# Earlier Wo loads on their own semaphores, a reordered load queue, and a shorter run of product steps before the attention loop

A Trainium2 kernel in raw Bass, reviewed for correctness before it was run.

## The reference

~~~python
import numpy as np
import jax
import jax.numpy as jnp
def _softmax(x, axis=-1):
    return jax.nn.softmax(x, axis=axis)
def _gelu(x):
    return jax.nn.gelu(x, approximate=True)
def _silu(x):
    return jax.nn.silu(x)
def _sigmoid(x):
    return jax.nn.sigmoid(x)
def _layernorm(x, axis=-1, eps=1e-05):
    m = jnp.mean(x, axis=axis, keepdims=True)
    v = jnp.var(x, axis=axis, keepdims=True)
    return (x - m) / jnp.sqrt(v + eps)
def _scatter_add(tgt, idx, src, axis=0):
    return tgt.at[idx].add(src)
def _segment_sum(src, seg, n):
    return jax.ops.segment_sum(src, seg, n)
kernel_name = 'mk_decoder_postln_d1_seqx_r8_7aa371'
def setup_inputs(seed: int=0):
    np.random.seed(seed)
    _w = jnp.asarray
    def _rec_inputs():
        import jax
        import jax.numpy as jnp
        _rk = jax.random.key(seed)
        x = -0.0002928 + 1 * jax.random.normal(jax.random.fold_in(_rk, 1), (2, 256, 256), jnp.float32)
        _lenS = 256 - jax.random.randint(jax.random.fold_in(_rk, 7), (2,), 0, max(1, 256 // 4) + 1, jnp.int32)
        _lenS2 = 512 - jax.random.randint(jax.random.fold_in(_rk, 8), (2,), 0, max(1, 512 // 4) + 1, jnp.int32)
        _ctx_512P = jax.random.normal(jax.random.fold_in(_rk, 11), (2, 16, 64), jnp.float32)
        _ctx_512c = jax.random.dirichlet(jax.random.fold_in(_rk, 511), 0.3 * jnp.ones((16,), jnp.float32), (2, 512))
        _ctx_512t = jnp.einsum('bsk,bkd->bsd', _ctx_512c, _ctx_512P)
        _ctx_512t = _ctx_512t * jax.lax.rsqrt(jnp.mean(jnp.square(_ctx_512t)) + 1e-12) * 0.953939
        ctx_512 = 0.000227908 + 0.99994 * (_ctx_512t + 0.3 * jax.random.normal(jax.random.fold_in(_rk, 611), (2, 512, 64), jnp.float32))
        return (x, ctx_512)
    x, ctx_512 = _rec_inputs()
    def _L0_attn_setup():
        import jax, jax.numpy as jnp
        import numpy as np
        import math
        H = 256
        NH = 16
        HD = H // NH
        LAT = 64
        B, S = (2, 256)
        ROPE_DIM = H // 4
        def _rope_cos_sin(seq_len, dim, base=10000.0):
            inv_freq = 1.0 / base ** (jnp.arange(0, dim, 2, dtype=jnp.float32) / dim)
            t = jnp.arange(seq_len, dtype=jnp.float32)
            freqs = jnp.outer(t, inv_freq)
            emb = jnp.concatenate([freqs, freqs], -1)
            return (jnp.cos(emb), jnp.sin(emb))
        def _apply_rotary(x, cos, sin):
            h = x.shape[-1] // 2
            x1, x2 = (x[..., :h], x[..., h:])
            return jnp.concatenate([x1 * cos - x2 * sin, x1 * sin + x2 * cos], -1)
        key = jax.random.key(seed)
        ks = jax.random.split(key, 8)
        def lin(k, out_d, in_d):
            k1, k2 = jax.random.split(k)
            return (jax.random.normal(k1, (out_d, in_d), jnp.float32) * 0.02, jax.random.normal(k2, (out_d,), jnp.float32) * 0.02)
        Wq_down, bq_down = lin(ks[0], LAT, H)
        Wkv_down, bkv_down = lin(ks[1], LAT, H)
        Wq_up, bq_up = lin(ks[2], H // 2, LAT)
        Wk_up, bk_up = lin(ks[3], H // 2, LAT)
        Wv_up, bv_up = lin(ks[4], H, LAT)
        Wo, bo = lin(ks[5], H, H)
        hidden_states = jax.random.normal(ks[6], (B, S, H), jnp.float32)
        return dict(hidden_states=hidden_states, Wq_down=Wq_down, bq_down=bq_down, Wkv_down=Wkv_down, bkv_down=bkv_down, Wq_up=Wq_up, bq_up=bq_up, Wk_up=Wk_up, bk_up=bk_up, Wv_up=Wv_up, bv_up=bv_up, Wo=Wo, bo=bo)
    _L0_attn_all = _L0_attn_setup()
    _L0_attn_in = {k: v for k, v in _L0_attn_all.items() if k in ('Wq_down', 'bq_down', 'Wkv_down', 'bkv_down', 'Wq_up', 'bq_up', 'Wk_up', 'bk_up', 'Wv_up', 'bv_up', 'Wo', 'bo')}
    del _L0_attn_all
    def _L0_xattn_setup():
        import jax, jax.numpy as jnp
        import numpy as np
        B, S, L = (2, 128, 128)
        DIM_Q, H, K, D_C, D_CQ, R = (256, 16, 128, 64, 192, 64)
        def _rope_tables(seq_len, dim, dtype):
            inv_freq = 1.0 / 10000.0 ** (jnp.arange(0, dim, 2, dtype=dtype) / dim)
            t = jnp.arange(seq_len, dtype=dtype)
            freqs = t[:, None] * inv_freq[None, :]
            sin = jnp.repeat(jnp.sin(freqs), 2, axis=-1)
            cos = jnp.repeat(jnp.cos(freqs), 2, axis=-1)
            return (sin, cos)
        def _rotate_half(x):
            h = x.shape[-1] // 2
            return jnp.concatenate([-x[..., h:], x[..., :h]], axis=-1)
        key = jax.random.key(seed)
        ks = jax.random.split(key, 8)
        s_in = 1.0 / np.sqrt(DIM_Q)
        s_k = 1.0 / np.sqrt(K)
        s_cq = 1.0 / np.sqrt(D_CQ)
        s_c = 1.0 / np.sqrt(D_C)
        return {'hidden_q': jax.random.normal(ks[0], (B, S, DIM_Q), jnp.float32), 'kv_c': jax.random.normal(ks[1], (B, L, D_C), jnp.float32), 'Wq': jax.random.normal(ks[2], (H * K, DIM_Q), jnp.float32) * s_in, 'w_kc_q': jax.random.normal(ks[3], (H, K, D_CQ), jnp.float32) * s_k, 'w_kc_kv': jax.random.normal(ks[4], (H, K, D_C), jnp.float32) * s_k, 'W_qr': jax.random.normal(ks[5], (H, D_CQ, R), jnp.float32) * s_cq / np.sqrt(R), 'W_kr': jax.random.normal(ks[6], (H, D_C, R), jnp.float32) * s_c, 'Wo': jax.random.normal(ks[7], (DIM_Q, H * K), jnp.float32) * s_k}
    _L0_xattn_all = _L0_xattn_setup()
    _L0_xattn_in = {k: v for k, v in _L0_xattn_all.items() if k in ('Wq', 'w_kc_q', 'w_kc_kv', 'W_qr', 'W_kr', 'Wo')}
    del _L0_xattn_all
    def _L0_ffn_setup():
        import jax, jax.numpy as jnp
        import numpy as np
        NUM_EXPERTS = 8
        TOP_K = 2
        ROUTE_SCALE = 1.0
        DIM = 256
        HIDDEN = 128
        BATCH, SEQ = (4, 64)
        def _moe(x, gate, expert_bias, w1, w2, w3, shared_w1, shared_w2, shared_w3):
            bs, slen, dim = x.shape
            xt = x.reshape(-1, dim)
            scores = jax.nn.sigmoid((xt @ gate.T).astype(jnp.float32))
            _, sel = jax.lax.top_k(scores + expert_bias[None, :], TOP_K)
            top_scores = jnp.take_along_axis(scores, sel, axis=1) * ROUTE_SCALE
            flat_sel = sel.reshape(-1)
            order = jnp.argsort(flat_sel, stable=True)
            scores_sorted = top_scores.reshape(-1)[order]
            token_idx = order // TOP_K
            expert_ids = flat_sel[order]
            routed = xt[token_idx]
            routed = (routed.astype(jnp.float32) * scores_sorted[:, None]).astype(x.dtype)
            xb = routed.astype(jnp.bfloat16)
            out_r = jnp.zeros_like(routed)
            for e in range(NUM_EXPERTS):
                w1e = w1[e].astype(jnp.bfloat16)
                w2e = w2[e].astype(jnp.bfloat16)
                w3e = w3[e].astype(jnp.bfloat16)
                h = jax.nn.silu(xb @ w1e.T) * (xb @ w3e.T)
                oe = (h @ w2e.T).astype(routed.dtype)
                out_r = out_r + jnp.where((expert_ids == e)[:, None], oe, 0.0)
            hs = jax.nn.silu(xt @ shared_w1.T) * (xt @ shared_w3.T)
            out = hs @ shared_w2.T
            out = out.at[token_idx].add(out_r)
            return out.reshape(bs, slen, dim)
        key = jax.random.key(seed)
        ks = jax.random.split(key, 9)
        s = 0.02
        return {'x': jax.random.normal(ks[0], (BATCH, SEQ, DIM), jnp.float32), 'gate': jax.random.normal(ks[1], (NUM_EXPERTS, DIM), jnp.float32) * s, 'expert_bias': jnp.zeros((NUM_EXPERTS,), jnp.float32), 'w1': jax.random.normal(ks[2], (NUM_EXPERTS, HIDDEN, DIM), jnp.float32) * s, 'w2': jax.random.normal(ks[3], (NUM_EXPERTS, DIM, HIDDEN), jnp.float32) * s, 'w3': jax.random.normal(ks[4], (NUM_EXPERTS, HIDDEN, DIM), jnp.float32) * s, 'shared_w1': jax.random.normal(ks[5], (HIDDEN, DIM), jnp.float32) * s, 'shared_w2': jax.random.normal(ks[6], (DIM, HIDDEN), jnp.float32) * s, 'shared_w3': jax.random.normal(ks[7], (HIDDEN, DIM), jnp.float32) * s}
    _L0_ffn_all = _L0_ffn_setup()
    _L0_ffn_in = {k: v for k, v in _L0_ffn_all.items() if k in ('gate', 'expert_bias', 'w1', 'w2', 'w3', 'shared_w1', 'shared_w2', 'shared_w3')}
    del _L0_ffn_all
    return {'x': x, 'ctx_512': ctx_512, 'L0_attn_Wq_down': _L0_attn_in['Wq_down'], 'L0_attn_bq_down': _L0_attn_in['bq_down'], 'L0_attn_Wkv_down': _L0_attn_in['Wkv_down'], 'L0_attn_bkv_down': _L0_attn_in['bkv_down'], 'L0_attn_Wq_up': _L0_attn_in['Wq_up'], 'L0_attn_bq_up': _L0_attn_in['bq_up'], 'L0_attn_Wk_up': _L0_attn_in['Wk_up'], 'L0_attn_bk_up': _L0_attn_in['bk_up'], 'L0_attn_Wv_up': _L0_attn_in['Wv_up'], 'L0_attn_bv_up': _L0_attn_in['bv_up'], 'L0_attn_Wo': _L0_attn_in['Wo'], 'L0_attn_bo': _L0_attn_in['bo'], 'L0_xattn_Wq': _L0_xattn_in['Wq'], 'L0_xattn_w_kc_q': _L0_xattn_in['w_kc_q'], 'L0_xattn_w_kc_kv': _L0_xattn_in['w_kc_kv'], 'L0_xattn_W_qr': _L0_xattn_in['W_qr'], 'L0_xattn_W_kr': _L0_xattn_in['W_kr'], 'L0_xattn_Wo': _L0_xattn_in['Wo'], 'L0_ffn_gate': _L0_ffn_in['gate'], 'L0_ffn_expert_bias': _L0_ffn_in['expert_bias'], 'L0_ffn_w1': _L0_ffn_in['w1'], 'L0_ffn_w2': _L0_ffn_in['w2'], 'L0_ffn_w3': _L0_ffn_in['w3'], 'L0_ffn_shared_w1': _L0_ffn_in['shared_w1'], 'L0_ffn_shared_w2': _L0_ffn_in['shared_w2'], 'L0_ffn_shared_w3': _L0_ffn_in['shared_w3']}
def reference(x, ctx_512, L0_attn_Wq_down, L0_attn_bq_down, L0_attn_Wkv_down, L0_attn_bkv_down, L0_attn_Wq_up, L0_attn_bq_up, L0_attn_Wk_up, L0_attn_bk_up, L0_attn_Wv_up, L0_attn_bv_up, L0_attn_Wo, L0_attn_bo, L0_xattn_Wq, L0_xattn_w_kc_q, L0_xattn_w_kc_kv, L0_xattn_W_qr, L0_xattn_W_kr, L0_xattn_Wo, L0_ffn_gate, L0_ffn_expert_bias, L0_ffn_w1, L0_ffn_w2, L0_ffn_w3, L0_ffn_shared_w1, L0_ffn_shared_w2, L0_ffn_shared_w3):
    import jax
    import jax.numpy as jnp
    def _L0_attn_ref(hidden_states, Wq_down, bq_down, Wkv_down, bkv_down, Wq_up, bq_up, Wk_up, bk_up, Wv_up, bv_up, Wo, bo):
        import jax, jax.numpy as jnp
        import numpy as np
        import math
        H = 256
        NH = 16
        HD = H // NH
        LAT = 64
        B, S = (2, 256)
        ROPE_DIM = H // 4
        def _rope_cos_sin(seq_len, dim, base=10000.0):
            inv_freq = 1.0 / base ** (jnp.arange(0, dim, 2, dtype=jnp.float32) / dim)
            t = jnp.arange(seq_len, dtype=jnp.float32)
            freqs = jnp.outer(t, inv_freq)
            emb = jnp.concatenate([freqs, freqs], -1)
            return (jnp.cos(emb), jnp.sin(emb))
        def _apply_rotary(x, cos, sin):
            h = x.shape[-1] // 2
            x1, x2 = (x[..., :h], x[..., h:])
            return jnp.concatenate([x1 * cos - x2 * sin, x1 * sin + x2 * cos], -1)
        bsz, seq, _ = hidden_states.shape
        q_lat = hidden_states @ Wq_down.T + bq_down
        kv_lat = hidden_states @ Wkv_down.T + bkv_down
        cos, sin = _rope_cos_sin(seq, ROPE_DIM)
        q_half = q_lat @ Wq_up.T + bq_up
        q = jnp.concatenate([q_half, _apply_rotary(q_half, cos, sin)], -1)
        k_half = kv_lat @ Wk_up.T + bk_up
        k = jnp.concatenate([k_half, _apply_rotary(k_half, cos, sin)], -1)
        v = kv_lat @ Wv_up.T + bv_up
        q = q.reshape(bsz, seq, NH, HD).transpose(0, 2, 1, 3)
        k = k.reshape(bsz, seq, NH, HD).transpose(0, 2, 1, 3)
        v = v.reshape(bsz, seq, NH, HD).transpose(0, 2, 1, 3)
        scores = jnp.einsum('bhqd,bhkd->bhqk', q, k) / math.sqrt(HD)
        attn = jax.nn.softmax(scores, axis=-1)
        out = jnp.einsum('bhqk,bhkd->bhqd', attn, v)
        out = out.transpose(0, 2, 1, 3).reshape(bsz, seq, H)
        return out @ Wo.T + bo
    def _L0_xattn_ref(hidden_q, kv_c, Wq, w_kc_q, w_kc_kv, W_qr, W_kr, Wo):
        import jax, jax.numpy as jnp
        import numpy as np
        B, S, L = (2, 128, 128)
        DIM_Q, H, K, D_C, D_CQ, R = (256, 16, 128, 64, 192, 64)
        def _rope_tables(seq_len, dim, dtype):
            inv_freq = 1.0 / 10000.0 ** (jnp.arange(0, dim, 2, dtype=dtype) / dim)
            t = jnp.arange(seq_len, dtype=dtype)
            freqs = t[:, None] * inv_freq[None, :]
            sin = jnp.repeat(jnp.sin(freqs), 2, axis=-1)
            cos = jnp.repeat(jnp.cos(freqs), 2, axis=-1)
            return (sin, cos)
        def _rotate_half(x):
            h = x.shape[-1] // 2
            return jnp.concatenate([-x[..., h:], x[..., :h]], axis=-1)
        b, s, _ = hidden_q.shape
        l = kv_c.shape[1]
        q_hk = (hidden_q @ Wq.T).reshape(b, s, H, K)
        q_big = jnp.einsum('bshk,hkq->bshq', q_hk, w_kc_q)
        sin, cos = _rope_tables(l, D_C, kv_c.dtype)
        kv_rope = kv_c * cos[None] + _rotate_half(kv_c) * sin[None]
        q_r = jnp.einsum('bshq,hqr->bhsr', q_big, W_qr)
        k_r = jnp.einsum('bld,hdr->bhlr', kv_rope, W_kr)
        scores = jnp.einsum('bhsr,bhlr->bhsl', q_r, k_r)
        attn = jax.nn.softmax(scores, axis=-1)
        ctx_c = jnp.einsum('bhsl,bld->bhsd', attn, kv_rope)
        ctx_lat = jnp.einsum('bhsd,hkd->bshk', ctx_c, w_kc_kv)
        out = ctx_lat.reshape(b, s, H * K) @ Wo.T
        return out
    def _L0_ffn_ref(x, gate, expert_bias, w1, w2, w3, shared_w1, shared_w2, shared_w3):
        import jax, jax.numpy as jnp
        import numpy as np
        NUM_EXPERTS = 8
        TOP_K = 2
        ROUTE_SCALE = 1.0
        DIM = 256
        HIDDEN = 128
        BATCH, SEQ = (4, 64)
        def _moe(x, gate, expert_bias, w1, w2, w3, shared_w1, shared_w2, shared_w3):
            bs, slen, dim = x.shape
            xt = x.reshape(-1, dim)
            scores = jax.nn.sigmoid((xt @ gate.T).astype(jnp.float32))
            _, sel = jax.lax.top_k(scores + expert_bias[None, :], TOP_K)
            top_scores = jnp.take_along_axis(scores, sel, axis=1) * ROUTE_SCALE
            flat_sel = sel.reshape(-1)
            order = jnp.argsort(flat_sel, stable=True)
            scores_sorted = top_scores.reshape(-1)[order]
            token_idx = order // TOP_K
            expert_ids = flat_sel[order]
            routed = xt[token_idx]
            routed = (routed.astype(jnp.float32) * scores_sorted[:, None]).astype(x.dtype)
            xb = routed.astype(jnp.bfloat16)
            out_r = jnp.zeros_like(routed)
            for e in range(NUM_EXPERTS):
                w1e = w1[e].astype(jnp.bfloat16)
                w2e = w2[e].astype(jnp.bfloat16)
                w3e = w3[e].astype(jnp.bfloat16)
                h = jax.nn.silu(xb @ w1e.T) * (xb @ w3e.T)
                oe = (h @ w2e.T).astype(routed.dtype)
                out_r = out_r + jnp.where((expert_ids == e)[:, None], oe, 0.0)
            hs = jax.nn.silu(xt @ shared_w1.T) * (xt @ shared_w3.T)
            out = hs @ shared_w2.T
            out = out.at[token_idx].add(out_r)
            return out.reshape(bs, slen, dim)
        return _moe(x, gate, expert_bias, w1, w2, w3, shared_w1, shared_w2, shared_w3)
    x = _layernorm(x + _L0_attn_ref(x, L0_attn_Wq_down, L0_attn_bq_down, L0_attn_Wkv_down, L0_attn_bkv_down, L0_attn_Wq_up, L0_attn_bq_up, L0_attn_Wk_up, L0_attn_bk_up, L0_attn_Wv_up, L0_attn_bv_up, L0_attn_Wo, L0_attn_bo), axis=-1)
    x = _layernorm(x + _L0_xattn_ref(x, ctx_512, L0_xattn_Wq, L0_xattn_w_kc_q, L0_xattn_w_kc_kv, L0_xattn_W_qr, L0_xattn_W_kr, L0_xattn_Wo), axis=-1)
    x = _layernorm(x + _L0_ffn_ref(x, L0_ffn_gate, L0_ffn_expert_bias, L0_ffn_w1, L0_ffn_w2, L0_ffn_w3, L0_ffn_shared_w1, L0_ffn_shared_w2, L0_ffn_shared_w3), axis=-1)
    return x
_drawn_inputs = setup_inputs
def setup_inputs(seed=0):
    import zlib
    import numpy as np
    out = dict(_drawn_inputs(seed))
    spreads = {'L0_ffn_expert_bias': (0.0, 0.8)}
    factors = {'L0_attn_Wq_down': 8.0,
     'L0_attn_bq_down': 8.0,
     'L0_attn_Wkv_down': 8.0,
     'L0_attn_bkv_down': 8.0,
     'L0_attn_Wq_up': 8.0,
     'L0_attn_bq_up': 8.0,
     'L0_attn_Wk_up': 8.0,
     'L0_attn_bk_up': 8.0,
     'L0_attn_Wv_up': 8.0,
     'L0_attn_bv_up': 8.0,
     'L0_attn_Wo': 8.0,
     'L0_attn_bo': 18.75,
     'L0_ffn_gate': 8.0,
     'L0_ffn_w1': 8.0,
     'L0_ffn_w2': 8.0,
     'L0_ffn_w3': 8.0,
     'L0_ffn_shared_w1': 5.152,
     'L0_ffn_shared_w2': 5.145,
     'L0_ffn_shared_w3': 5.128}
    for name, (base, spread) in spreads.items():
        noise = np.random.default_rng([zlib.crc32(name.encode()), seed]).standard_normal(out[name].shape)
        drawn = base * np.exp(spread * noise) if base else spread * noise
        out[name] = jnp.asarray(drawn.astype(out[name].dtype))
    for name, factor in factors.items():
        out[name] = (out[name] * factor).astype(out[name].dtype)
    return out
~~~

## The kernel before

This version passed the check below.

Parts that the change does not touch are left out, as marked.

~~~python
from contextlib import ExitStack
import concourse.bass as bass
from concourse import mybir
F32 = mybir.dt.float32
F32R = mybir.dt.float32r
BF16 = mybir.dt.bfloat16
ACT = mybir.ActivationFunctionType
ALU = mybir.AluOpType
AX = mybir.AxisListType
P = 128
D = 256
T = 512
NT = T // P
SEQ = 256
NH = 16
HD = 16
NQUAD = NH // 4
NPAIR = NH // 2
LK = 512
DC = 64
NKC = LK // P
NE = 8
EPS = 1e-5
KROWS = 3 * HD
NUNIT = 2 * NPAIR
NGRP = 2 * NQUAD
ALAG = 3
LAG = 2
NQ = 2 * LAG + 1
def decoder_layer(nc, x, ctx, Wq_down, bq_down, Wkv_down, bkv_down, Wq_up, bq_up, Wk_up, bk_up, Wv_up,
# ... lines 31 to 33 left out
    with stack:
        def sb(name, shape, dt=F32, scope=stack):
            return scope.enter_context(nc.sbuf_tensor(name, shape, dt))
        def sem(name):
            return stack.enter_context(nc.semaphore(name))
# ... lines 39 to 64 left out
        KA = sb("KA", [P, 2 * LK], F32R)
        KB = sb("KB", [DC + 4, 2 * LK], F32R)
# ... lines 67 to 77 left out
        CT = sb("CT", [P, NQUAD, T], scope=early)
        CN = sb("CN", [P, NQUAD, T], scope=early)
# ... lines 80 to 91 left out
        wqr1 = sb("wqr1", [P, NPAIR, DC], scope=early)
        wo = sb("wo", [P, 2, NH * P], scope=early)
        wckv = sb("wckv", [P, NH, DC], scope=early)
        C_sb = sb("C_sb", [P, 3, D], scope=early)
# ... lines 96 to 99 left out
        kv_scope = ExitStack()
        kv_raw = sb("kv_raw", [P, 2 * NKC, DC], scope=kv_scope)
        kvc_sb = sb("kvc_sb", [P, NKC, DC], scope=kv_scope)
        kvs_sb = sb("kvs_sb", [P, NKC, DC], scope=kv_scope)
        kv_tmp = sb("kv_tmp", [P, 2 * NKC, DC], scope=kv_scope)
        kv_scope.close()
        QS = sb("QS", [P, NPAIR, T], F32R, scope=early)
        KS = sb("KS", [P, NPAIR, T], F32R, scope=early)
        wkr = sb("wkr", [P, NPAIR, P], scope=early)
        bo_row = sb("bo_row", [P, D], scope=early)
        bv_row = sb("bv_row", [P, D], scope=early)
        bias_d = sb("bias_d", [P, 1], scope=early)
        bias_u = sb("bias_u", [P, 4], scope=early)
        early.close()
        late = ExitStack()
        ctxn = sb("ctxn", [P, NPAIR, T], scope=late)
        x2 = sb("x2", [P, NT, D], scope=late)
        x2T = sb("x2T", [P, 2, T], scope=late)
        y = sb("y", [P, NT, D], scope=late)
        xe = sb("xe", [P, 2, NE, 2, SEQ], BF16, scope=late)
        xs = sb("xs", [P, NE, 2, D], BF16, scope=late)
        sil = sb("sil", [P, 3, SEQ], scope=late)
        hid = sb("hid", [P, 3, SEQ], BF16, scope=late)
        hsh = sb("hsh", [P, 2, SEQ], scope=late)
        w2T = sb("w2T", [P, NE, D], BF16, scope=late)
        QA = sb("QA", [P, NQ, 2, SEQ], F32R, scope=late)
        QB = sb("QB", [DC + 4, NQ, 2, SEQ], F32R, scope=late)
        xmneg = sb("xmneg", [P, 4, 2, 2], scope=late)
        xmhi = sb("xmhi", [P, 4, 2, 2], F32R, scope=late)
        xmsplit = sb("xmsplit", [P, 4, 2, 2, 2], scope=late)
        psums = sb("psums", [P, 2, 512], scope=late)
        xrcp = sb("xrcp", [P, 2, SEQ], scope=late)
        w1n = sb("w1n", [P, NE, D], BF16, scope=late)
        w3n = sb("w3n", [P, NE, D], BF16, scope=late)
        w2n = sb("w2n", [P, 2, NE, P], BF16, scope=late)
        w13T = sb("w13T", [P, NE, 2, 2, P], BF16, scope=late)
        sw13n = sb("sw13n", [P, 2, D], scope=late)
        sw2n = sb("sw2n", [P, 2, P], scope=late)
        sw13T = sb("sw13T", [P, 2, 2, P], scope=late)
        sw2T = sb("sw2T", [P, D], scope=late)
        gate_n = sb("gate_n", [NE, D], scope=late)
        gateT = sb("gateT", [P, 2, NE], scope=late)
        ebias = sb("ebias", [P, NE], scope=late)
        before = sb("before", [P, NE, NE], scope=late)
        gexp = sb("gexp", [P, NT, NE], scope=late)
        gsc = sb("gsc", [P, 4, NT, NE], scope=late)
        cmp = sb("cmp", [P, NT, NE, 2, NE], scope=late)
        late.close()
        ps = stack.enter_context(nc.psum_tensor("ps", [P, 8, 512], F32))
        ld_x = sem("ld_x")
        ld_down = sem("ld_down")
        ld_up = sem("ld_up")
        ld_wos = sem("ld_wos")
        ld_bias = sem("ld_bias")
        ld_rope = sem("ld_rope")
        ld_bv = sem("ld_bv")
        ld_bo = sem("ld_bo")
        ld_kv = sem("ld_kv")
        ld_wkr = sem("ld_wkr")
        ld_wc = [sem(f"ld_wc{g}") for g in range(4)]
        ld_wg = [sem(f"ld_wg{g}") for g in range(4)]
        consts = sem("consts")
        mask_set = sem("mask_set")
        zeros_ready = sem("zeros_ready")
        ones_ready = sem("ones_ready")
        xT_ps = sem("xT_ps")
        xT_act = sem("xT_act")
        xT_dve = sem("xT_dve")
        wd_ps = sem("wd_ps")
        wd_sb = sem("wd_sb")
        wu_ps = sem("wu_ps")
        wu_sb = sem("wu_sb")
        wop_pad = sem("wop_pad")
        wop_ps = sem("wop_ps")
        wop_sb = sem("wop_sb")
        wkr_ps = sem("wkr_ps")
        wkr_sb = sem("wkr_sb")
        lat_ps = sem("lat_ps")
        lat_sb = sem("lat_sb")
        up_ps = sem("up_ps")
        half_sb = sem("half_sb")
        rot_tmp = sem("rot_tmp")
        rot_sb = sem("rot_sb")
        v_ps = sem("v_ps")
        v_sb = sem("v_sb")
        v_init = sem("v_init")
        hi_sb = sem("hi_sb")
        lo_sb = sem("lo_sb")
        scratch_w = [sem(f"scratch_w{h}") for h in range(2)]
        stack_ld = [sem(f"stack_ld{h}") for h in range(2)]
        max_ps = sem("max_ps")
        max_sb = sem("max_sb")
        mhi_sb = sem("mhi_sb")
        msplit_sb = sem("msplit_sb")
        mT_ps = sem("mT_ps")
        mT_sb = sem("mT_sb")
        m_ld = [sem(f"m_ld{i}") for i in range(NGRP)]
        exp_ps = sem("exp_ps")
        exp_sb = sem("exp_sb")
        pv_done = sem("pv_done")
        ct_sb = sem("ct_sb")
        sum_ps = sem("sum_ps")
        rcp_sb = sem("rcp_sb")
        cn_sb = sem("cn_sb")
        C_ps = sem("C_ps")
        C_out = sem("C_out")
        D_ps = sem("D_ps")
        D_out = sem("D_out")
        M_ps = sem("M_ps")
        M_out = sem("M_out")
        WoT_ps = sem("WoT_ps")
        WoT_out = sem("WoT_out")
        U_ps = sem("U_ps")
        U_out = sem("U_out")
        kv_rot = sem("kv_rot")
        kvT_ps = sem("kvT_ps")
        kvT_sb = sem("kvT_sb")
        kvT_lo = sem("kvT_lo")
        xbo = sem("xbo")
        proj_ps = [sem(f"proj_ps{k}") for k in range(2)]
        r_sb = [sem(f"r_sb{k}") for k in range(3)]
        st_sb = [sem(f"st_sb{k}") for k in range(3)]
        mv_sb = [sem(f"mv_sb{k}") for k in range(3)]
        ve_sb = [sem(f"ve_sb{k}") for k in range(3)]
        rstd_sb = [sem(f"rstd_sb{k}") for k in range(3)]
        norm_sb = [sem(f"norm_sb{k}") for k in range(3)]
        nT_ps = [sem(f"nT_ps{k}") for k in range(2)]
        nT_sb = [sem(f"nT_sb{k}") for k in range(2)]
        q_ps = sem("q_ps")
        qhi_sb = sem("qhi_sb")
        qlo_sb = sem("qlo_sb")
        xmax_ps = sem("xmax_ps")
        xmax_sb = sem("xmax_sb")
        xmhi_sb = sem("xmhi_sb")
        xmsplit_sb = sem("xmsplit_sb")
        xmT_ps = sem("xmT_ps")
        xm_sb = sem("xm_sb")
        xexp_ps = sem("xexp_ps")
        xexp_sb = sem("xexp_sb")
        xadd_sb = sem("xadd_sb")
        xlast_sb = sem("xlast_sb")
        xsum_done = sem("xsum_done")
        xpv_done = sem("xpv_done")
        xrcp_sb = sem("xrcp_sb")
        ctxn_sb = sem("ctxn_sb")
        ld_moe = sem("ld_moe")
        ld_sh = sem("ld_sh")
        ew_ps = sem("ew_ps")
        ew_sb = sem("ew_sb")
        shw_ps = sem("shw_ps")
        shw_sb = sem("shw_sb")
        const2 = sem("const2")
        gate_ps = sem("gate_ps")
        gexp_sb = sem("gexp_sb")
        route = [sem(f"route{b}") for b in range(2)]
        xs_sb = sem("xs_sb")
        xeT_ps = sem("xeT_ps")
        xe_sb = sem("xe_sb")
        up_done = sem("up_done")
        sil_sb = sem("sil_sb")
        hid_sb = sem("hid_sb")
        down_done = sem("down_done")
        stored = sem("stored")
        scratch = nc.dram_tensor("head_scratch", [2, 2, NPAIR, 2 * HD, T], F32, kind="Internal").ap()
        block = stack.enter_context(nc.Block())
        x_rows = x.rearrange("b (u p) d -> p (b u) d", p=P)
        wo_view = xWo.rearrange("(c p) n -> p c n", p=P)
        @block.sync
        def _(sp):
            sp.dma_start(x_nat[:], x_rows).then_inc(ld_x, 16)
            sp.dma_start(wd_nat[0:DC, :], Wkv_down).then_inc(ld_down, 16)
            sp.dma_start(wd_nat[DC:P, :], Wq_down).then_inc(ld_down, 16)
            sp.dma_start(wu_nat[:, 0:DC], Wk_up).then_inc(ld_up, 16)
            sp.dma_start(wu_nat[:, DC:P], Wq_up).then_inc(ld_up, 16)
            sp.dma_start(wv_nat[:], Wv_up.rearrange("(c p) l -> p c l", p=P)).then_inc(ld_up, 16)
            bd = bkv_down.rearrange("(p a) -> p a", a=1)
            sp.dma_start(bias_d[0:DC, :], bd).then_inc(ld_bias, 16)
            sp.dma_start(bias_d[DC:P, :], bq_down.rearrange("(p a) -> p a", a=1)).then_inc(ld_bias, 16)
            def products_1(g):
                hs = slice(4 * g, 4 * g + 4)
                sp.dma_start(wq[:, hs, :], xWq.rearrange("(h k) i -> k h i", k=P)[:, hs, :]).then_inc(ld_wc[g], 16)
                sp.dma_start(wcq[:, hs, :], w_kc_q.rearrange("h k q -> k h q")[:, hs, :]).then_inc(ld_wc[g], 16)
            def products_2(g):
                hs, pairs = slice(4 * g, 4 * g + 4), slice(2 * g, 2 * g + 2)
                sp.dma_start(wo[:, :, 512 * g:512 * g + 512], wo_view[:, :, 512 * g:512 * g + 512]).then_inc(ld_wg[g], 16)
                sp.dma_start(wqr0[:, hs, :], W_qr[hs, 0:P, :].rearrange("h q r -> q h r")).then_inc(ld_wg[g], 16)
                qr = W_qr[:, P:192, :].rearrange("(p two) q r -> two q p r", two=2)
                for k in range(2):
                    sp.dma_start(wqr1[DC * k:DC * k + DC, pairs, :], qr[k][:, pairs, :]).then_inc(ld_wg[g], 16)
                sp.dma_start(wckv[:, hs, :], w_kc_kv.rearrange("h k d -> k h d")[:, hs, :]).then_inc(ld_wg[g], 16)
            for k, bias in enumerate([bk_up, bq_up]):
                v = bias.rearrange("(p a) -> p a", a=1)
                sp.dma_start(bias_u[:, 2 * k:2 * k + 1], v).then_inc(ld_bias, 16)
                sp.dma_start(bias_u[0:DC, 2 * k + 1:2 * k + 2], v[DC:P]).then_inc(ld_bias, 16)
                sp.dma_start(bias_u[DC:P, 2 * k + 1:2 * k + 2], v[0:DC]).then_inc(ld_bias, 16)
            sp.dma_start(rs[:], rope_s).then_inc(ld_rope, 16)
            sp.dma_start(rc[:], rope_c).then_inc(ld_rope, 16)
            products_1(0)
            sp.dma_start(bv_row[:], bv_up.rearrange("(a n) -> a n", a=1).broadcast_to([P, D])).then_inc(ld_bv, 16)
            products_2(0)
            def heads_out(half):
                for kq in range(2):
                    sp.wait_ge(hi_sb, 2 * half + kq + 1)
                    sp.dma_start(scratch[half, kq, :, 0:HD, :], dhi[:, kq, half, :].bitcast(F32)).then_inc(scratch_w[half], 16)
                    sp.wait_ge(lo_sb, 2 * half + kq + 1)
                    sp.dma_start(scratch[half, kq, :, HD:, :], dlo[:, kq, half, :].bitcast(F32)).then_inc(scratch_w[half], 16)
            def heads_in(half):
                sp.wait_ge(scratch_w[half], 64)
                if half == 0:
                    sp.wait_ge(ones_ready, 1)
                    sp.wait_ge(kv_rot, 10)
                for par in range(2):
                    k_rows, q_rows = (scratch[half, kq].rearrange("(p two) r t -> two r p t", two=2)[par] for kq in range(2))
                    r0, slots = 64 * par, slice(4 * half, 4 * half + 4)
                    for dst, src in [(KS[r0:r0 + HD], k_rows[0:HD]), (KS[r0 + HD:r0 + KROWS], k_rows),
                                     (QS[r0:r0 + 2 * HD], q_rows), (QS[r0 + 2 * HD:r0 + KROWS], q_rows[0:HD])]:
                        sp.dma_start(dst[:, slots, :].bitcast(F32), src).then_inc(stack_ld[half], 16)
            heads_out(0)
            heads_out(1)
            heads_in(0)
            sp.wait_ge(zeros_ready, 1)
            kr = W_kr.rearrange("(p two) d r -> two d p r", two=2)
            sp.dma_start(wkr[0:DC, :, 0:DC], kr[0]).then_inc(ld_wkr, 16)
            sp.dma_start(wkr[DC:P, :, DC:P], kr[1]).then_inc(ld_wkr, 16)
            heads_in(1)
            sp.dma_start(wos_nat[:], Wo.rearrange("(c p) n -> p c n", p=P)).then_inc(ld_wos, 16)
            sp.dma_start(bo_row[:], bo.rearrange("(a n) -> a n", a=1).broadcast_to([P, D])).then_inc(ld_bo, 16)
            products_1(1)
            products_2(1)
            for i in range(NGRP):
                b, g = i // NQUAD, i % NQUAD
                if i in (1, 3):
                    products_1(2 + i // 2)
                    products_2(2 + i // 2)
                sp.wait_ge(mT_sb, i + 1)
                for hh in range(4):
                    h = 4 * g + hh
                    r0 = 64 * (h % 2) + KROWS
                    sp.dma_start(QS[r0:r0 + 2, h // 2, b * SEQ:(b + 1) * SEQ].bitcast(F32),
                                 mT[2 * hh:2 * hh + 2, i % 2, :].bitcast(F32)).then_inc(m_ld[i], 16)
            sp.wait_ge(M_out, NPAIR)
            sp.wait_ge(U_out, NPAIR)
            sp.wait_ge(exp_sb, 4 * NGRP)
            sp.dma_start(sw13n[:, 0, :], sw1).then_inc(ld_sh, 16)
            sp.dma_start(sw13n[:, 1, :], sw3).then_inc(ld_sh, 16)
            sp.dma_start(sw2n[:], sw2.rearrange("(c p) h -> p c h", p=P)).then_inc(ld_sh, 16)
            sp.dma_start(gate_n[:], gate).then_inc(ld_sh, 16)
            sp.dma_start(ebias[:], expert_bias.rearrange("(a e) -> a e", a=1).broadcast_to([P, NE])).then_inc(ld_sh, 16)
            out_rows = out.rearrange("b (u p) d -> p (b u) d", p=P)
            for t in range(NT):
                sp.wait_ge(norm_sb[2], t + 1)
                sp.dma_start(out_rows[:, t, :], y[:, t, :]).then_inc(stored, 16)
            sp.wait_ge(stored, 16 * NT)
        @block.gpsimd
        def _(pool):
            g = nc.gpsimd
            pool.dma_start(kv_raw[:], ctx.rearrange("b (j p) c -> p (b j) c", p=P)).then_inc(ld_kv, 16)
            pool.dma_start(kvc_sb[:], kv_c).then_inc(ld_kv, 16)
            pool.dma_start(kvs_sb[:], kv_s).then_inc(ld_kv, 16)
            g.memset(ident[:], 0.0).then_inc(consts, 1)
            pool.wait_ge(consts, 1)
            g.affine_select(out=ident[:], in_=ident[:], pattern=[[-1, P]], compare_op=ALU.not_equal, fill=1.0,
                            base=0, channel_multiplier=1).then_inc(consts, 1)
            g.memset(wkr[:], 0.0).then_inc(zeros_ready, 1)
            g.memset(ones64[:], 1.0).then_inc(consts, 1)
            g.memset(eps_col[:], EPS).then_inc(consts, 1)
            g.memset(mhalf[:], -0.5).then_inc(consts, 1)
            g.memset(own_rows[:], 1.0).then_inc(mask_set, 1)
            pool.wait_ge(mask_set, 1)
            g.affine_select(out=own_rows[:], in_=own_rows[:], pattern=[[-2, 2]], compare_op=ALU.is_ge, fill=0.0,
                            base=0, channel_multiplier=1).then_inc(mask_set, 1)
            pool.wait_ge(mask_set, 2)
            g.affine_select(out=own_rows[:], in_=own_rows[:], pattern=[[2, 2]], compare_op=ALU.is_ge, fill=0.0,
                            base=1, channel_multiplier=-1).then_inc(mask_set, 1)
            g.tensor_copy(identb[:], ident[:]).then_inc(consts, 1)
            pool.wait_ge(ld_kv, 48)
            for b in range(2):
                bs = slice(NKC * b, NKC * b + NKC)
                H = DC // 2
                g.tensor_tensor(kv_tmp[:, bs, 0:H], kv_raw[:, bs, H:DC], kvs_sb[:, :, 0:H], ALU.mult).then_inc(kv_rot, 1)
                g.tensor_tensor(kv_tmp[:, bs, H:DC], kv_raw[:, bs, 0:H], kvs_sb[:, :, H:DC], ALU.mult).then_inc(kv_rot, 1)
                g.tensor_tensor(kv_dup[:, bs, 0, :], kv_raw[:, bs, :], kvc_sb[:], ALU.mult).then_inc(kv_rot, 1)
                pool.wait_ge(kv_rot, 5 * b + 3)
                g.tensor_tensor(kv_dup[:, bs, 0, :], kv_dup[:, bs, 0, :], kv_tmp[:, bs, :], ALU.add).then_inc(kv_rot, 1)
                pool.wait_ge(kv_rot, 5 * b + 4)
                g.tensor_copy(kv_dup[:, bs, 1, :], kv_dup[:, bs, 0, :]).then_inc(kv_rot, 1)
            g.memset(V1[:], 0.0).then_inc(v_init, 1)
            g.memset(WoP_nat[:], 0.0).then_inc(v_init, 1)
            pool.wait_ge(v_init, 2)
            g.memset(V1[:, :, :, HD:HD + 1], 1.0).then_inc(v_init, 1)
            pool.wait_ge(ld_wos, 16)
            for c in range(2):
                g.tensor_copy(WoP_nat[:, c, :, 0:HD],
                              wos_nat[:, c, :].rearrange("p (h r) -> p h r", r=HD)).then_inc(wop_pad, 1)
            g.memset(sel[:], 0.0).then_inc(consts, 1)
            pool.wait_ge(consts, 7)
            g.affine_select(out=sel[:].rearrange("p (g r) -> p g r", g=4), in_=sel[:].rearrange("p (g r) -> p g r", g=4),
                            pattern=[[-32, 4], [0, 32]], compare_op=ALU.not_equal, fill=1.0,
                            base=-HD, channel_multiplier=1).then_inc(consts, 1)
            pool.wait_ge(ld_bo, 16)
            pool.wait_ge(xT_ps, 2)
            for t in range(NT):
                g.tensor_tensor(x_nat[:, t, :], x_nat[:, t, :], bo_row[:], ALU.add).then_inc(xbo, 1)
            def reciprocal_root(k, t):
                pool.wait_ge(mv_sb[k], t + 1)
                g.tensor_tensor(rstd[:, k, t, 0:1], mv[:, k, t, 1:2], eps_col[:], ALU.add).then_inc(ve_sb[k], 1)
                pool.wait_ge(ve_sb[k], t + 1)
                g.tensor_tensor(rstd[:, k, t, 1:2], rstd[:, k, t, 0:1], mhalf[:], ALU.pow).then_inc(rstd_sb[k], 1)
            pool.wait_ge(consts, 8)
            for t in range(2):
                reciprocal_root(0, t)
            pool.wait_ge(exp_sb, 4 * NGRP)
            pool.wait_ge(M_out, NPAIR)
            pool.wait_ge(U_out, NPAIR)
            pool.dma_start(w1n[:], w1.rearrange("e h i -> h e i")).then_inc(ld_moe, 16)
            pool.dma_start(w3n[:], w3.rearrange("e h i -> h e i")).then_inc(ld_moe, 16)
            for c in range(2):
                pool.dma_start(w2n[:, c, :, :], w2[:, c * P:(c + 1) * P, :].rearrange("e p h -> p e h")).then_inc(ld_moe, 16)
            g.memset(before[:], 1.0).then_inc(const2, 1)
            pool.wait_ge(const2, 1)
            g.affine_select(out=before[:], in_=before[:], pattern=[[1, NE], [-1, NE]], compare_op=ALU.is_gt, fill=0.0,
                            base=0, channel_multiplier=0).then_inc(const2, 1)
            for n in range(NUNIT + LAG - 1):
                m = n - LAG
                if m >= 0:
                    s = m % 2
                    pool.wait_ge(xexp_sb, NKC * m + 2)
                    if m >= 2:
                        pool.wait_ge(xsum_done, m - 1)
                    g.tensor_tensor(psums[:, s, :], probs[:, s, 0, :], probs[:, s, 1, :], ALU.add).then_inc(xadd_sb, 1)
                    for kc in range(2, NKC):
                        pool.wait_ge(xexp_sb, NKC * m + kc + 1)
                        pool.wait_ge(xadd_sb, 3 * m + kc - 1)
                        g.tensor_tensor(psums[:, s, :], psums[:, s, :], probs[:, s, kc, :], ALU.add).then_inc(xadd_sb, 1)
                if n in (3, 4):
                    reciprocal_root(0, n - 1)
                if n == NPAIR + LAG + 2:
                    reciprocal_root(1, 0)
                if n == NPAIR + LAG + 3:
                    reciprocal_root(1, 1)
            reciprocal_root(1, 2)
            reciprocal_root(1, 3)
            for t in range(NT):
                reciprocal_root(2, t)
        STEPS = 5
        PRE = 5
        def up_bank(q):
            return 4 + q % 3
        def scaled_bank(q):
            return (6, 7)[q % 2] if q < NE else (7, 1)[q % 2]
        def v_bank(t):
            return (4, 0)[t // 2]
        def query_bank(n):
            return 5 if n == 1 else 6
        @block.tensor
        def _(pe):
            def bank(k):
                return ps[:, k, :]
            pe.wait_ge(consts, 2)
            pe.wait_ge(ld_x, 16)
            for c in range(2):
                for t in range(NT):
                    mm = pe.transpose(ps[:, c, t * P:(t + 1) * P], x_nat[:, t, c * P:(c + 1) * P], ident[:])
                mm.then_inc(xT_ps, 1)
            pe.wait_ge(ld_down, 32)
            for c in range(2):
                mm = pe.transpose(ps[:, 2, c * P:(c + 1) * P], wd_nat[:, c * P:(c + 1) * P], ident[:])
            mm.then_inc(wd_ps, 1)
            pe.wait_ge(ld_up, 48)
            pe.transpose(ps[:, 3, 0:P], wu_nat[:], ident[:])
            for c in range(2):
                mm = pe.transpose(ps[0:DC, 3, P + c * P:2 * P + c * P], wv_nat[:, c, :], ident[:])
            mm.then_inc(wu_ps, 1)
            pe.wait_ge(wd_sb, 1)
            pe.wait_ge(xT_act, 1)
            pe.wait_ge(xT_dve, 1)
            for c in range(2):
                mm = pe.matmul(bank(6), WdT[:, c, :], xT[:, c, :], start=(c == 0), stop=(c == 1))
            mm.then_inc(lat_ps, 1)
            pe.wait_ge(wu_sb, 2)
            pe.wait_ge(lat_sb, 1)
            for kq in range(2):
                rows = slice(DC * kq, DC * kq + DC)
                pe.matmul(bank(2 * kq), WuT[rows, :], lat[rows, :], start=True, stop=True).then_inc(up_ps, 1)
                for s in range(2):
                    mm = pe.matmul(ps[DC * s:DC * s + DC, 2 * kq + 1, :], WuT[rows, DC * (1 - s):DC * (1 - s) + DC],
                                   lat[rows, :], start=True, stop=True)
                mm.then_inc(up_ps, 1)
            pe.wait_ge(half_sb, 1)
            for t in range(NT):
                mm = pe.matmul(ps[:, v_bank(t), (t % 2) * D:(t % 2) * D + D], lat[0:DC, t * P:(t + 1) * P], WvT[:],
                               start=True, stop=True)
            mm.then_inc(v_ps, 1)
            def attn_max(i, j):
                b, g = i // NQUAD, i % NQUAD
                t, hp = 2 * b + j // 2, j % 2
                n = 4 * i + j
                if n == 0:
                    pe.wait_ge(kvT_sb, 2)
                    pe.wait_ge(kvT_lo, 1)
                if j == 0 and i < NQUAD and g % 2 == 0:
                    pe.wait_ge(stack_ld[g // 2], 8 * 16)
                if n >= 2:
                    pe.wait_ge(max_sb, n - 1)
                for k in range(2):
                    h = 4 * g + hp + 2 * k
# ... lines 506 to 509 left out
            def attn_maxT(i):
                pe.wait_ge(msplit_sb, i + 1)
                pe.wait_ge(WoT_out, sum(1 for k in range(min(PRE + 4 * i + 6, STEPS * NPAIR)) if k % STEPS == 1))
                for u in range(2):
                    mm = pe.transpose(ps[0:8, 7, u * P:(u + 1) * P],
# ... lines 515 to 539 left out
                        mm = pe.matmul(ps[32 * hh:32 * hh + 32, 4, 0:SEQ], V1[:, 2 * b + kc, 4 * g + hh, :],
                                       probs[:, i % 2, hh, kc * SEQ:(kc + 1) * SEQ], start=(kc == 0), stop=(kc == 1),
                                       tile_position=(0, 32 * hh))
                mm.then_inc(pv_done, 1)
            def attn_sum(i):
                b, g = i // NQUAD, i % NQUAD
                if i == 0:
                    pe.wait_ge(consts, 8)
                pe.wait_ge(ct_sb, i + 1)
                pe.matmul(ps[:, 4, SEQ:2 * SEQ], sel[:], CT[:, g, b * SEQ:(b + 1) * SEQ], start=True, stop=True).then_inc(sum_ps, 1)
            def attn_proj(t, o, gs):
                pe.wait_ge(cn_sb, NQUAD * (t // 2 + 1))
                for g in gs:
                    mm = pe.matmul(o, CN[:, g, t * P:(t + 1) * P], WoPT[:, g, :], start=(g == 0), stop=(g == NQUAD - 1))
                if NQUAD - 1 in gs:
                    mm.then_inc(proj_ps[0], 1)
            def normed_T(k, src, t, bank_no):
                pe.wait_ge(norm_sb[k], t + 1)
                for c in range(2):
                    mm = pe.transpose(ps[:, bank_no, c * P:(c + 1) * P], src[:, t, c * P:(c + 1) * P], ident[:])
                mm.then_inc(nT_ps[k], 1)
            def context_T():
                pe.wait_ge(kv_rot, 10)
                pe.wait_ge(v_sb, 2)
                pe.wait_ge(half_sb, 1)
                pe.wait_ge(rot_tmp, 2)
                for j in range(2 * NKC):
                    mm = pe.transpose(ps[:, j // NKC, (j % NKC) * P:(j % NKC + 1) * P],
                                      kv_dup[:, j, :, :].rearrange("p s d -> p (s d)"), ident[:])
                mm.then_inc(kvT_ps, 1)
            def wkr_T():
                pe.wait_ge(ld_wkr, 32)
                pe.wait_ge(half_sb, 2)
                pe.wait_ge(rot_tmp, 4)
                for p in range(NPAIR):
                    mm = pe.transpose(ps[:, 2 + p // 4, (p % 4) * P:(p % 4 + 1) * P], wkr[:, p, :], ident[:])
                mm.then_inc(wkr_ps, 1)
            def padded_wo_T():
                pe.wait_ge(wkr_sb, 1)
                pe.wait_ge(wop_pad, 2)
                for g in range(4):
                    for c in range(2):
                        mm = pe.transpose(ps[:, 2 + g // 2, (g % 2) * D + c * P:(g % 2) * D + (c + 1) * P],
                                          WoP_nat[:, c, 4 * g:4 * g + 4, :].rearrange("p h r -> p (h r)"), ident[:])
                mm.then_inc(wop_ps, 1)
            def step_C(p):
                if p % 2 == 0:
                    pe.wait_ge(ld_wc[p // 2], 32)
                if p >= 1:
                    pe.wait_ge(M_out, p)
                    pe.wait_ge(U_out, p)
                    pe.wait_ge(D_out, p)
                for k in range(2):
                    pe.matmul(ps[:, 5, k * D:(k + 1) * D], wcq[:, 2 * p + k, 0:P], wq[:, 2 * p + k, :], start=True, stop=True)
                for k in range(2):
                    mm = pe.matmul(ps[DC * k:DC * k + DC, 6, 0:D], wcq[:, 2 * p + k, P:192], wq[:, 2 * p + k, :],
                                   start=True, stop=True)
                mm.then_inc(C_ps, 1)
            def step_WoT(p):
                if p % 2 == 0:
                    pe.wait_ge(ld_wg[p // 2], 80)
                if p >= 1:
                    pe.wait_ge(WoT_out, p)
                if STEPS * p + 1 - PRE >= 6:
                    pe.wait_ge(mT_sb, min(NGRP, (STEPS * p - 1 - PRE) // 4))
                for k in range(2):
                    for c in range(2):
                        mm = pe.transpose(ps[:, 7, k * D + c * P:k * D + (c + 1) * P],
                                          wo[:, c, (2 * p + k) * P:(2 * p + k + 1) * P], ident[:])
                mm.then_inc(WoT_ps, 1)
            def step_D(p):
                if p % 2 == 0:
                    pe.wait_ge(ld_wg[p // 2], 80)
                pe.wait_ge(C_out, p + 1)
                for k in range(2):
                    o = ps[DC * k:DC * k + DC, 6, D:2 * D]
                    pe.matmul(o, wqr0[:, 2 * p + k, :], C_sb[:, k, :], start=True, stop=False)
                    mm = pe.matmul(o, wqr1[DC * k:DC * k + DC, p, :], C_sb[DC * k:DC * k + DC, 2, :], start=False, stop=True)
                mm.then_inc(D_ps, 1)
            def step_U(p):
                pe.wait_ge(WoT_out, p + 1)
                for k in range(2):
                    mm = pe.matmul(ps[DC * k:DC * k + DC, 5, 0:D], wckv[:, 2 * p + k, :], WoT_sb[:, k, :],
                                   start=True, stop=True)
                mm.then_inc(U_ps, 1)
            def step_M(p):
                pe.wait_ge(D_out, p + 1)
                pe.wait_ge(U_out, p + 1)
                if p == 0:
                    pe.wait_ge(wkr_sb, 1)
                for c in range(2):
                    mm = pe.matmul(ps[:, 5, D + c * P:D + (c + 1) * P], D_sb[:, c * P:(c + 1) * P], wkrT[:, p, :],
                                   start=True, stop=True)
                mm.then_inc(M_ps, 1)
            steps = [step_C, step_WoT, step_D, step_U, step_M]
            def step(k):
                if k == 4:
                    wkr_T()
                steps[k % STEPS](k // STEPS)
                if k == 1:
                    context_T()
            for k in range(PRE):
                step(k)
            for i in range(NGRP + ALAG - 1):
                for j in range(4):
                    if i < NGRP:
                        attn_max(i, j)
                    if i == 2 and j == 0:
                        padded_wo_T()
                    if i >= ALAG:
                        attn_exp(i - ALAG, j)
                    if i >= ALAG + 2 and j == 0:
                        attn_sum(i - ALAG - 2)
                    if i >= ALAG + 1 and j == 2:
                        attn_pv(i - ALAG - 1)
                    if i == NGRP and j >= 2:
                        if j == 2:
                            pe.wait_ge(max_sb, 4 * NGRP)
                        attn_proj(j - 2, ps[:, j - 2, 0:D], range(NQUAD))
                    if i == NGRP + 1 and j >= 2:
                        normed_T(0, x1, j - 2, j - 2)
                    k = PRE + 4 * i + j
                    if k < STEPS * NPAIR:
                        step(k)
                    if 1 <= i <= NGRP and j == 1:
                        attn_maxT(i - 1)
            def query(n):
                b, p = n // NPAIR, n % NPAIR
                if n == 0:
                    pe.wait_ge(nT_sb[0], 2)
                    pe.wait_ge(D_out, NPAIR)
                    pe.wait_ge(M_out, NPAIR)
                if n == NPAIR:
# ... lines 673 to 926 left out
        def _(act):
# ... lines 928 to 982 left out
            def step(k):
# ... lines 984 to 988 left out
                if k == 1:
# ... lines 990 to 993 left out
                    a.activation(KB[0:DC, :], KA[0:DC, :].bitcast(F32), ACT.Copy).then_inc(kvT_sb, 1)
            for k in range(PRE):
                step(k)
            for i in range(NGRP + ALAG - 1):
                for j in range(4):
# ... lines 999 to 1002 left out
                    if i == NGRP + 1 and j >= 2:
                        normed_T(0, x1T, j - 2, j - 2)
                    k = PRE + 4 * i + j
                    if k < STEPS * NPAIR:
                        step(k)
# ... lines 1008 to 1335 left out
_INS = ['x', 'ctx_512', 'L0_attn_Wq_down', 'L0_attn_bq_down', 'L0_attn_Wkv_down', 'L0_attn_bkv_down', 'L0_attn_Wq_up',
# ... lines 1337 to 1340 left out
def rotary_tables():
# ... lines 1342 to 1346 left out
    rope_c = np.tile(cos.T, (4, 2))
    rope_s = np.concatenate([np.tile(-sin.T, (2, 2)), np.tile(sin.T, (2, 2))], 0)
# ... lines 1349 to 1354 left out
def kernel(**inputs):
# ... lines 1356 to 1360 left out
    for name, a in [(n, inputs[n]) for n in _INS] + list(zip(["rope_c", "rope_s", "kv_c", "kv_s"], rotary_tables())):
        a = np.ascontiguousarray(a)
        arrays[f"in_{name}"] = a
        args.append(nc.dram_tensor(f"in_{name}", a.shape, mybir.dt.from_np(a.dtype), kind="ExternalInput").ap())
    args.append(nc.dram_tensor("out_0", (2, SEQ, D), F32, kind="ExternalOutput").ap())
# ... lines 1366 to 1369 left out
~~~

## The change

The change aims to start the self-attention score loop sooner. The `wo` slices move to `products_1` with their own semaphores `ld_wo[g]`, so the WoT transposes no longer wait for the `W_qr` and `w_kc_kv` loads. On the sync queue, the first half of the head stacks is written out and read back ahead of the second half. `PRE` falls from 5 to 1, so four more of the cross-attention weight-product steps run inside the attention loop instead of in front of it.

~~~diff
--- before.py
+++ after.py
@@ -156,8 +156,9 @@
         ld_bo = sem("ld_bo")
         ld_kv = sem("ld_kv")
         ld_wkr = sem("ld_wkr")
         ld_wc = [sem(f"ld_wc{g}") for g in range(4)]
+        ld_wo = [sem(f"ld_wo{g}") for g in range(4)]
         ld_wg = [sem(f"ld_wg{g}") for g in range(4)]
         consts = sem("consts")
         mask_set = sem("mask_set")
         zeros_ready = sem("zeros_ready")
@@ -278,11 +279,11 @@
             def products_1(g):
                 hs = slice(4 * g, 4 * g + 4)
                 sp.dma_start(wq[:, hs, :], xWq.rearrange("(h k) i -> k h i", k=P)[:, hs, :]).then_inc(ld_wc[g], 16)
                 sp.dma_start(wcq[:, hs, :], w_kc_q.rearrange("h k q -> k h q")[:, hs, :]).then_inc(ld_wc[g], 16)
+                sp.dma_start(wo[:, :, 512 * g:512 * g + 512], wo_view[:, :, 512 * g:512 * g + 512]).then_inc(ld_wo[g], 16)
             def products_2(g):
                 hs, pairs = slice(4 * g, 4 * g + 4), slice(2 * g, 2 * g + 2)
-                sp.dma_start(wo[:, :, 512 * g:512 * g + 512], wo_view[:, :, 512 * g:512 * g + 512]).then_inc(ld_wg[g], 16)
                 sp.dma_start(wqr0[:, hs, :], W_qr[hs, 0:P, :].rearrange("h q r -> q h r")).then_inc(ld_wg[g], 16)
                 qr = W_qr[:, P:192, :].rearrange("(p two) q r -> two q p r", two=2)
                 for k in range(2):
                     sp.dma_start(wqr1[DC * k:DC * k + DC, pairs, :], qr[k][:, pairs, :]).then_inc(ld_wg[g], 16)
@@ -295,9 +296,8 @@
             sp.dma_start(rs[:], rope_s).then_inc(ld_rope, 16)
             sp.dma_start(rc[:], rope_c).then_inc(ld_rope, 16)
             products_1(0)
             sp.dma_start(bv_row[:], bv_up.rearrange("(a n) -> a n", a=1).broadcast_to([P, D])).then_inc(ld_bv, 16)
-            products_2(0)
             def heads_out(half):
                 for kq in range(2):
                     sp.wait_ge(hi_sb, 2 * half + kq + 1)
                     sp.dma_start(scratch[half, kq, :, 0:HD, :], dhi[:, kq, half, :].bitcast(F32)).then_inc(scratch_w[half], 16)
@@ -314,14 +314,15 @@
                     for dst, src in [(KS[r0:r0 + HD], k_rows[0:HD]), (KS[r0 + HD:r0 + KROWS], k_rows),
                                      (QS[r0:r0 + 2 * HD], q_rows), (QS[r0 + 2 * HD:r0 + KROWS], q_rows[0:HD])]:
                         sp.dma_start(dst[:, slots, :].bitcast(F32), src).then_inc(stack_ld[half], 16)
             heads_out(0)
-            heads_out(1)
+            products_2(0)
             heads_in(0)
             sp.wait_ge(zeros_ready, 1)
             kr = W_kr.rearrange("(p two) d r -> two d p r", two=2)
             sp.dma_start(wkr[0:DC, :, 0:DC], kr[0]).then_inc(ld_wkr, 16)
             sp.dma_start(wkr[DC:P, :, DC:P], kr[1]).then_inc(ld_wkr, 16)
+            heads_out(1)
             heads_in(1)
             sp.dma_start(wos_nat[:], Wo.rearrange("(c p) n -> p c n", p=P)).then_inc(ld_wos, 16)
             sp.dma_start(bo_row[:], bo.rearrange("(a n) -> a n", a=1).broadcast_to([P, D])).then_inc(ld_bo, 16)
             products_1(1)
@@ -441,9 +442,9 @@
             reciprocal_root(1, 3)
             for t in range(NT):
                 reciprocal_root(2, t)
         STEPS = 5
-        PRE = 5
+        PRE = 1
         def up_bank(q):
             return 4 + q % 3
         def scaled_bank(q):
             return (6, 7)[q % 2] if q < NE else (7, 1)[q % 2]
@@ -596,9 +597,9 @@
                                    start=True, stop=True)
                 mm.then_inc(C_ps, 1)
             def step_WoT(p):
                 if p % 2 == 0:
-                    pe.wait_ge(ld_wg[p // 2], 80)
+                    pe.wait_ge(ld_wo[p // 2], 16)
                 if p >= 1:
                     pe.wait_ge(WoT_out, p)
                 if STEPS * p + 1 - PRE >= 6:
                     pe.wait_ge(mT_sb, min(NGRP, (STEPS * p - 1 - PRE) // 4))
@@ -608,9 +609,9 @@
                                           wo[:, c, (2 * p + k) * P:(2 * p + k + 1) * P], ident[:])
                 mm.then_inc(WoT_ps, 1)
             def step_D(p):
                 if p % 2 == 0:
-                    pe.wait_ge(ld_wg[p // 2], 80)
+                    pe.wait_ge(ld_wg[p // 2], 64)
                 pe.wait_ge(C_out, p + 1)
                 for k in range(2):
                     o = ps[DC * k:DC * k + DC, 6, D:2 * D]
                     pe.matmul(o, wqr0[:, 2 * p + k, :], C_sb[:, k, :], start=True, stop=False)
~~~

## The check

The check is the build for the chip, then a run in the instruction-level simulator with its race detector on. The run must end, and the outputs must be finite and agree with the reference within bounds. The ways it can end:

A. it passes
B. a data race: two accesses to the same memory (SBUF, PSUM or DRAM) that nothing orders, a PSUM bank conflict among them
C. a semaphore race: a wait that different increments can meet, or an increment or clear that is not ordered with a wait and can change what the wait sees
D. deadlock or hang: instructions wait on each other for ever, whether the build finds the cycle, the simulator stops, or the run times out
E. NaN or inf turns up in an output or on the way
F. wrong values: finite, but they differ from the reference by more than the check allows
G. a read of memory that was never written or still holds another tile's data, or an access out of bounds
H. the build refuses the kernel: no space, an operand or instruction that the hardware rules do not allow, or a check of the builder such as low-precision accumulation
I. the chip stops the program with an error

## The review, before the run

**`PRE` and the order of PE's instructions (least trust).** `PRE` does more than pace the product steps. Two one-off jobs hang on step numbers in PE's `step(k)`: `wkr_T()` at `k == 4` and `context_T()` at `if k == 1:`.

With `PRE = 5`, the loop `for k in range(PRE): step(k)` issued steps 0 to 4. `context_T` was therefore in the stream before the attention loop. With `PRE = 1`, only `step(0)`, which is `step_C(0)`, comes first.

PE then enters the loop at i=0, j=0, in this order:

1. `attn_max(0, 0)` has n = 0 and issues `pe.wait_ge(kvT_sb, 2)` and `pe.wait_ge(kvT_lo, 1)`.
2. Only later in the same trip is `k = PRE + 4 * i + j` = 1, and `step(1)` runs `step_WoT(0)` and then `context_T()`.

`context_T` is the only visible place with `mm.then_inc(kvT_ps, 1)`. The visible `kvT_sb` increment is on ACT, under `if k == 1:`, where `KB[0:DC, :]` is copied from `KA`. `KA` holds the transposed context, which comes from banks 0 and 1 that `context_T` fills. The lines before that copy are not shown, but the earlier version passed under the race detector, so they must wait for `kvT_ps`. `kvT_lo` belongs to the same data.

The cycle is: PE waits for `kvT_sb` ≥ 2, ACT waits for `kvT_ps` ≥ 1, and `kvT_ps` comes from a PE instruction behind PE's own wait. PE's stream is in order, so nothing breaks it. Sync then stays at `sp.wait_ge(mT_sb, i + 1)`, and GpSimd stays at its first `mv_sb[0]` wait. The diff does not move `context_T`, the waits or the loop body.

**Bank reuse behind the same ordering.** `context_T` writes banks 0 and 1. The tail waits for all of `max_sb` before projecting into those banks, so the score maxima appear to use them too. Dropping the wait would not be a repair: the transposes would follow a live score tile.

**`wkr_T`.** It moves to i=0, j=3. It writes banks 2 and 3, and `padded_wo_T` at i=2 still waits for `wkr_sb`. `step_M(0)`, also k = 4, follows it. No new cycle here.

**Load semaphores.** `ld_wg[g]` now gets `wqr0`, two `wqr1` halves and `wckv`: 4 × 16 = 64, matching `pe.wait_ge(ld_wg[p // 2], 64)`. `ld_wo[g]` gets one DMA, matching 16. `ld_wc[g]` still gets 32. `step_U(p)` reads `wckv` after `step_D(p)` in PE order, so the `ld_wg` wait covers it although `step_WoT` no longer waits for that semaphore. Four more semaphores bring the kernel to about 150, below the 256 that the Trainium skill's overview gives per NeuronCore, of which some are reserved.

**Sync queue.** `heads_in(0)` needs `scratch_w[0]` at 64, which is four DMAs from `heads_out(0)`. `heads_in(1)` follows `heads_out(1)`. `scratch` is indexed by half, so the halves do not overlap. `kv_rot` reaches 10 on GpSimd without sync's help. `zeros_ready` precedes the `wkr` loads. No cycle is visible.

**Other uses of `PRE`.** `attn_maxT` counts WoT steps below `PRE + 4 * i + 6`. For i=0 that is range(7), with steps 1 and 6, so it asks for `WoT_out` ≥ 2. It runs at i=1, j=1, after step 5 + 1 = 6 has been issued, so it is consistent. `step_WoT(2)` is k=11: 11 − 1 = 10 ≥ 6, so it waits for `mT_sb` ≥ (10 − 1 − 1) // 4 = 2. It runs at i=2, j=2, after `attn_maxT(1)` at j=1. Safe.

**Shapes, dtypes, numerics.** Unchanged; the same `wo` slice is loaded.

Chances: A 2%, B 2%, C 0.5%, D 94%, E 0.3%, F 0.5%, G 0.3%, H 0.3%, I 0.1%.

Forecast: D.

## The result

The version deadlocked.

~~~text
DeadlockException: Deadlock detected!
simulate(): machine quiescent with 23 timeline(s) still parked — deadlock:
  core 0 I-125: parked on SemWait { wait: SyncWait { sync_type: semaphore, id: 158, ant_name: Some("mT_sb"), wait_mode: sem_ge_imm, wait_value: Some(1), wait_reg: None }, receive_overhead_ns: 0 }
  core 0 I-2357: parked on SemWait { wait: SyncWait { sync_type: semaphore, id: 180, ant_name: Some("WoT_ps"), wait_mode: sem_ge_imm, wait_value: Some(1), wait_reg: None }, receive_overhead_ns: 8 }
  core 0 I-2359: parked on DeviceAcquire { device: Engine { engine: Activation, component: WAIT_STAGE }, role: OTHER, parts: DeviceParts { mask: 65535, mode: 0 } }
  core 0 I-2361: parked on DeviceAcquire { device: Engine { engine: Activation, component: WAIT_STAGE }, role: OTHER, parts: DeviceParts { mask: 65535, mode: 0 } }
  core 0 I-250: parked on SemWait { wait: SyncWait { sync_type: semaphore, id: 197, ant_name: Some("mv_sb0"), wait_mode: sem_ge_imm, wait_value: Some(1), wait_reg: None }, receive_overhead_ns: 35 }
  core 0 I-252: parked on DeviceAcquire { device: Engine { engine: Pool, component: WAIT_STAGE }, role: OTHER, parts: DeviceParts { mask: 65535, mode: 0 } }
  core 0 I-254: parked on DeviceAcquire { device: Engine { engine: Pool, component: WAIT_STAGE }, role: OTHER, parts: DeviceParts { mask: 65535, mode: 0 } }
  core 0 I-256: parked on DeviceAcquire { device: Engine { engine: Pool, component: WAIT_STAGE }, role: OTHER, parts: DeviceParts { mask: 65535, mode: 0 } }
  core 0 I-259: parked on DeviceAcquire { device: Engine { engine: Pool, component: WAIT_STAGE }, role: OTHER, parts: DeviceParts { mask: 65535, mode: 0 } }
  core 0 I-3027: parked on SemWait { wait: SyncWait { sync_type: semaphore, id: 186, ant_name: Some("kvT_sb"), wait_mode: sem_ge_imm, wait_value: Some(1), wait_reg: None }, receive_overhead_ns: 7 }
  core 0 I-3029: parked on DeviceAcquire { device: Engine { engine: DVE, component: WAIT_STAGE }, role: OTHER, parts: DeviceParts { mask: 65535, mode: 0 } }
  core 0 I-3031: parked on DeviceAcquire { device: Engine { engine: DVE, component: WAIT_STAGE }, role: OTHER, parts: DeviceParts { mask: 65535, mode: 0 } }
  core 0 I-3033: parked on DeviceAcquire { device: Engine { engine: DVE, component: WAIT_STAGE }, role: OTHER, parts: DeviceParts { mask: 65535, mode: 0 } }
  core 0 I-3035: parked on DeviceAcquire { device: Engine { engine: DVE, component: WAIT_STAGE }, role: OTHER, parts: DeviceParts { mask: 65535, mode: 0 } }
[cut]
~~~

## The repair

A later version passed the same check. Against the failing version:

~~~diff
--- before.py
+++ after.py
@@ -437,19 +437,19 @@
                 if n == NPAIR + LAG + 2:
                     reciprocal_root(1, 0)
                 if n == NPAIR + LAG + 3:
                     reciprocal_root(1, 1)
             reciprocal_root(1, 2)
             reciprocal_root(1, 3)
             for t in range(NT):
                 reciprocal_root(2, t)
         STEPS = 5
-        PRE = 1
+        PRE = 5
         def up_bank(q):
             return 4 + q % 3
         def scaled_bank(q):
             return (6, 7)[q % 2] if q < NE else (7, 1)[q % 2]
         def v_bank(t):
             return (4, 0)[t // 2]
         def query_bank(n):
             return 5 if n == 1 else 6
         @block.tensor
~~~

## Why

The fault is `PRE = 1`. PE's `step(k)` carries one-off jobs pinned to step numbers, and `context_T()` runs under `if k == 1:`. `PRE` decides how many steps are issued before the attention loop.

PE's instructions in code order, with `PRE = 1`:

1. `for k in range(PRE): step(k)` issues only step 0, `step_C(0)`.
2. At i=0, j=0, `attn_max(0, 0)` has n = 0 and waits: `pe.wait_ge(kvT_sb, 2)`, then `pe.wait_ge(kvT_lo, 1)`.
3. Later in the same trip, `k = PRE + 4 * i + j` gives 1. Step 1 is `step_WoT(0)`, which ends in `mm.then_inc(WoT_ps, 1)`. `context_T()` follows and ends in `mm.then_inc(kvT_ps, 1)`.

The waiter is item 2. What it needs follows from item 3, which stands behind it in the same stream.

On ACT, the visible producer of `kvT_sb` is the copy into `KB[0:DC, :]` under `if k == 1:`. The printed list has I-2357 parked on `WoT_ps` ≥ 1, with I-2359 and I-2361 queued behind it at the Activation wait stage. So ACT is still at the first WoT result and has not come to that copy.

PE therefore waits for `kvT_sb`, whose increment follows ACT's wait for `WoT_ps`, and the first `WoT_ps` increment follows PE's own wait. The cycle needs only these two engines.

The other printed parks are consequences:

- I-3027 waits for `kvT_sb` ≥ 1, with DVE instructions queued after it. `kvT_sb` is therefore still 0.
- I-125 waits for `mT_sb` ≥ 1, which is sync's `sp.wait_ge(mT_sb, i + 1)` at i=0.
- I-250 waits for `mv_sb0` ≥ 1, which is GpSimd's `reciprocal_root(0, 0)`.

Sync's place at `mT_sb` shows that it had passed its waits for `hi_sb`, `lo_sb`, `scratch_w`, `kv_rot` and `zeros_ready`. The reordered queue had not stopped it.

The repair is one line, `PRE = 1` back to `PRE = 5`. Steps 0 to 4 are again issued before the loop on PE, and ACT's matching `for k in range(PRE)` moves with them. `step_WoT(0)` and `context_T()` then precede `attn_max(0, 0)`, so the cycle is gone. This cures the order. In the code shown no wait is removed, and the wait counts computed from `PRE` in `attn_maxT` and `step_WoT` return to those of the version before the change. It does give up the shorter run of steps in front of the loop.

Everything else in the change stays in the passing version: `ld_wo`, the moved `wo` load, the counts 16 and 64, and the order of `heads_out` and `products_2` on sync. None of it took part.

By the code shown, `PRE = 2` would also put step 1 ahead of the loop (not run). The DVE code and part of ACT's are left out, so whether that value passes is open.

The message is cut: 14 of the 23 parked timelines are printed, and PE's is not among them. PE's place is inferred from the code and from the one-line repair. The exact waits in ACT's step 1, and which instruction increments `kvT_lo`, are not shown.

## On a chip

The kernel should hang on a chip too (not run there): PE's semaphore wait stands ahead of the instructions that lead to its own release. This rests on the code and on the Trainium skill's page "Debugging Trainium Hangs", which lists an unsatisfiable set of semaphore waits as a cause of kernel hangs.

## The review in hindsight

The forecast and the cause were right. The deciding step was to write out PE's instruction order under the new constant and see that "Only later in the same trip is `k = PRE + 4 * i + j` = 1", after `attn_max(0, 0)` has already waited for `kvT_sb`.

The cycle that the review named holds as a dependency, but ACT stopped one link sooner. The review wrote "ACT waits for `kvT_ps` ≥ 1", but the run shows the Activation side parked on `WoT_ps` ≥ 1. The visible code pointed to this: step 1 on PE is `step_WoT(0)` first and `context_T()` second, and ACT's `step(k)` has its `if k == 1:` block after lines that are left out, where its ordinary work would stand. A cycle already closes one instruction group earlier than stated, between the same two engines. The repaired version passes with the new load semaphores and the reordered sync queue in place, which agrees with the review's view of them.

## What to carry to other kernels

When a constant sets how many steps run before a loop, list the one-off jobs tied to particular step numbers and find where each lands under the new value. Then, on each engine, check that no wait stands ahead of an instruction in the same stream that must run before the wait can be met. Issue what the loop's first wait depends on ahead of that wait: here the step that leads to `kvT_sb` had moved behind the wait for it.
